# A change to a kernel

A Trainium2 kernel in raw Bass. Each change is traced through the code before it is run; then its result is given, and at the end why.

## The inputs

From the reference program:

~~~python
kernel_name = 'mk_cond_resid_d2_seqx_r4_e79b26'
~~~

The reference program's inputs, by name, type and shape:

~~~text
x: float32 [2, 1024, 256]
cond_1024: float32 [2, 256]
L0_cond_W_in: float32 [256, 256]
L0_cond_b_in: float32 [256]
L0_cond_Wih0: float32 [768, 256]
L0_cond_Whh0: float32 [768, 256]
L0_cond_bih0: float32 [768]
L0_cond_bhh0: float32 [768]
L0_cond_Wih1: float32 [768, 256]
L0_cond_Whh1: float32 [768, 256]
L0_cond_bih1: float32 [768]
L0_cond_bhh1: float32 [768]
L0_cond_W_out: float32 [256, 256]
L0_cond_b_out: float32 [256]
L0_cond_W_gate: float32 [256, 256]
L0_cond_b_gate: float32 [256]
L1_cond_router_W: float32 [512, 8]
L1_cond_router_bias: float32 [8]
L1_cond_w1: float32 [256, 512]
L1_cond_w3: float32 [256, 512]
L1_cond_w2: float32 [512, 256]
L1_cond_W1e: float32 [8, 256, 256]
L1_cond_W2e: float32 [8, 256, 256]
~~~

## The kernel

This version passes the check below. Parts that the changes do not touch are left out, as marked.

~~~python
from contextlib import ExitStack
import concourse.bass as bass
from concourse import mybir
from concourse.alu_op_type import AluOpType as ALU
ACT = mybir.ActivationFunctionType
AX = mybir.AxisListType
F32 = mybir.dt.float32
P = 128
B, T, D = 2, 1024, 256
KT = D // P
NQ = 4
U = D // NQ
UB = U // 32
NGATE = 4
CH = 16
ROWS = CH * B
GROUPS = 6 * [8 * CH] + [7 * CH, 5 * CH, 4 * CH]
LAG = CH + 3
SHORT = 56 * CH
ELT = 4
ROW = 2 + UB * ELT
STEP = B * ROW
HS, E, HE = 512, 8, 256
TB = 512
TG = max(GROUPS) * B
SH = HS // P
UNITS = [("s", i) for i in range(SH)] + [("e", i) for i in range(E)]
def places_biases(t):
    return CH <= t < T - CH
def r_first(l, t):
    s = t + LAG * l
    return s % CH not in ((0, 4, 8, 12) if s >= SHORT else (4, 12))
def projection_pieces(l):
    return {4: 0, 12: 1} if l == 0 else {0: 0, 1: 1}
def mixing_pieces():
    free = [s for s in range(1, GROUPS[0]) if s % CH > 2]
    pieces = [(i, q, kt) for i in range(KT, KT * B * T // TB) for q in range(2) for kt in range(KT)]
    return dict(zip(free, pieces))
class Mixture:
    def __init__(self, first, steps, window):
        self.first, self.end, self.steps, self.window = first, first + steps, steps, window
        self.begin = self.end + LAG + 5
        self.sparse = window >= GROUPS[0]
        self.pieces = range(2 if steps > 5 * CH else 1)
        self.y_done = f"y{KT - 1}{self.pieces[-1]}"
        self.ops = {k: [] for k in ("pe", "act", "dve")}
        self.when, self.value, self.engine = {}, {}, {}
    def add(self, engine, name, waits, issue, beside=False, even=False):
        last = self.ops[engine][-1][0] if self.ops[engine] else -1
        gap = lambda w: 2 if engine == "pe" and self.engine[w] != "pe" else 0 if engine != "pe" and self.engine[w] == "pe" else 1
        h = max([self.when[w] + gap(w) for w in waits] + [last + (0 if beside else 1)])
        while self.busy(engine, h) or even and self.sparse and h % 2:
            h += 1
# ... lines 54 to 57 left out
    def busy(self, engine, h):
        j, part = (h // 2 + self.begin) % CH, h % 2
        if engine == "pe":
            return j in projection_pieces(part ^ 1) or part == 1 and (self.sparse or self.window > 5 * CH and j % 8 != 6)
        if engine == "act":
            return ((j - LAG) if part else j) % CH == 2 or self.sparse and part == 1
        return (j, part) in ((13, 0), (1, 1), (2, 1)) or self.sparse and (j, part) == (14, 0)
    def half(self, name):
        return self.when[name] // self.window
    def total(self, engine, half):
        return sum(1 for n, e in self.engine.items() if e == engine and self.half(n) == half)
    def past_half(self, engine, half):
        mine = [o for o in self.ops[engine] if o[0] // self.window == half]
        late = [k for k, o in enumerate(mine) if any(self.half(w) != half for w in o[2])]
        if late or half == 0:
            k = max(late, default=0)
            return half, k + 1, mine[k][0]
        before = [o for o in self.ops[engine] if o[0] // self.window == half - 1]
        return half - 1, len(before), before[-1][0]
    def past_slot(self, half):
        return max(max(self.past_half(k, half)[2] for k in self.ops), half * self.window) // 2
def gru_moe_kernel(nc, a, out):
    with ExitStack() as ctx:
        def sb(name, *shape):
            return ctx.enter_context(nc.sbuf_tensor(name, list(shape), F32))
        def sem(name):
            return ctx.enter_context(nc.semaphore(name))
        w_in = sb("w_in", P, KT, D)
        w_x = [sb(f"w_x{l}", P, KT, NQ, 3 * U) for l in range(2)]
        w_h = [sb(f"w_h{l}", P, KT, NQ, 3 * U) for l in range(2)]
        biases = [sb(f"biases{l}", P, NGATE * U) for l in range(2)]
        w_out = sb("w_out", P, KT, D)
        w_gate = sb("w_gate", P, KT, D)
        w_r = sb("w_r", P, 2 * KT, 32)
# ... lines 92 to 95 left out
        w_2e = sb("w_2e", P, E, KT, D)
        b_in = sb("b_in", P, KT)
        b_out = sb("b_out", P, KT)
        b_gate = sb("b_gate", P, KT)
        b_r = sb("b_r", P, 1)
        cond = sb("cond", P, KT, B)
        ones = sb("ones", P, ROWS)
        x_t = sb("x_t", P, KT, T * B)
        mixed = sb("mixed", P, KT, T * B + ROWS)
        hist = sb("hist", P, KT, ROWS + T * B)
        w_b = [hist[:, 0, l * NQ * NGATE * U:(l + 1) * NQ * NGATE * U].rearrange("p (q u) -> p q u", q=NQ) for l in range(2)]
        in_bias = sb("in_bias", P, KT, B)
        gate_th = sb("gate_th", P, KT, B)
        gate1 = sb("gate1", P, KT, B)
        b_gate_half = sb("b_gate_half", P, KT)
        r_bias = sb("r_bias", P, B)
        stage = [sb(f"stage{l}", P, KT, ROWS) for l in range(2)]
        cells = [sb(f"cells{l}", P, CH * STEP) for l in range(2)]
        factors = [sb(f"factors{l}", P, STEP) for l in range(2)]
# ... lines 115 to 119 left out
        NB = TG // 32
# ... lines 121 to 139 left out
        banks = [ctx.enter_context(nc.psum_tensor(f"bank{i}", [P, 512], F32)) for i in range(8)]
        r_sums = [[banks[l][:, p * U:(p + 1) * U] for p in range(2)] for l in range(2)]
        sums = [[banks[2 + l][:, p * NGATE * U:(p + 1) * NGATE * U] for p in range(2)] for l in range(2)]
        acc = banks[4][:, :].rearrange("p (m n) -> p m n", m=KT)
        ups = [banks[5 + i][:, :].rearrange("p (m n) -> p m n", n=TG) for i in range(2)]
        SCAN = 2 * 3 * ROWS * UB
        n_scan = [banks[7][:, SCAN + 3 * B * UB * l:SCAN + 3 * B * UB * (l + 1)] for l in range(2)]
        n_first = [banks[7][:, 3 * ROWS * UB * l:3 * ROWS * UB * (l + 1)].rearrange("p (r b e) -> p r b e", b=UB, e=3) for l in range(2)]
        s_ld = sem("s_ld")
        s_xld = [sem(f"s_xld{i}") for i in range(B * T // TB)]
        s_bld = sem("s_bld")
        s_wld = [sem(f"s_wld{l}") for l in range(2)]
        s_mld = sem("s_mld")
        s_set = sem("s_set")
        s_pad = sem("s_pad")
        s_rld = sem("s_rld")
        s_bias = sem("s_bias")
        s_zero = sem("s_zero")
        s_mps = sem("s_mps")
        s_cps = sem("s_cps")
        s_mix = sem("s_mix")
        s_gate = sem("s_gate")
        s_stg = sem("s_stg")
        s_bps = sem("s_bps")
        s_bsb = sem("s_bsb")
        s_x0 = sem("s_x0")
        s_hist = sem("s_hist")
        KINDS = ("r", "pe", "turn", "for_n", "n", "for_h", "h", "pool", "bias", "x", "xn", "go")
        sets = [[{k: sem(f"s_{k}{l}_{p}") for k in KINDS} for p in range(2)] for l in range(2)]
        m_sets = [{k: sem(f"m_{k}_{p}") for k in ("pe", "dve", "act", "out", "go")} for p in range(2)]
        def numbers(semaphores):
            nums = [s.num for s in semaphores.values()]
            assert nums == list(range(nums[0], nums[0] + len(nums)))
            return range(nums[0], nums[0] + len(nums))
        first_loads = [(w_in, "w_in"), (b_in, "b_in"), (cond, "cond"), (w_gate, "w_gate"), (b_gate, "b_gate")]
        gru_loads = [[(w_x[l], f"w_x{l}"), (w_h[l], f"w_h{l}")] for l in range(2)]
        late_loads = [(w_out, "w_out"), (w_1, "w_1"), (w_3, "w_3"), (w_2, "w_2"), (w_1e, "w_1e"), (w_2e, "w_2e"),
                      (b_out, "b_out")]
        NTB = B * T // TB
        def load_x(sp, nb):
            sp.dma_start(x_t[:, :, nb * TB:(nb + 1) * TB], a["x_t"][:, :, nb * TB:(nb + 1) * TB]).then_inc(s_xld[nb], 16)
        def own_rows(j):
            return slice(B * j, B * j + B)
        def cell_part(ap, e):
            return ap.rearrange("p (r x) -> p r x", x=ROW)[:, :, 2 + e::ELT]
        def step_rows(l, j):
            return cells[l][:, j * STEP:(j + 1) * STEP]
        def step_cells(l, j, first=2):
            return cells[l][:, j * STEP + first:(j + 1) * STEP - 2 + first]
        def held(l):
            return cell_part(cells[l][:], 1).rearrange("p r k -> p k r")
        def state_tile(l, j, kt):
            return held(l)[:, kt, 0:B * (j + 1)]
        def schedule(s0, n):
            for s in range(s0, s0 + n):
                yield s, (s if s < T else None), (s - LAG if 0 <= s - LAG < T else None)
        def by_columns(pe, ps, w, x, start, stop):
            for g in range(NQ):
                strip = slice(32 * g, 32 * g + 32)
                mm = pe.matmul(ps[strip], w[:, strip], x, start=start, stop=stop, tile_position=(0, 32 * g),
                               skip_group_check=True)
            return mm
        def by_quarters(pe, ps, w, x, start, stop):
            for g in range(NQ):
                mm = pe.matmul(ps[32 * g:32 * g + 32], w, x, start=start, stop=stop, tile_position=(0, 32 * g),
                               skip_group_check=True)
            return mm
        def feature_tile(w, m):
            return w[:, m * P:(m + 1) * P]
        def mix_input(pe, i, q, kt):
            nb, m = divmod(i, KT)
            if q == kt == 0:
                if m == 0:
                    pe.wait_ge(s_xld[nb], 16)
                if i >= 3:
                    pe.wait_ge(s_mix, B * (i - 2))
            at = TB // 2 * q
            mm = by_columns(pe, banks[4 + i % 3][:, at:at + TB // 2], feature_tile(w_in[:, kt], m),
                            x_t[:, kt, nb * TB + at:nb * TB + at + TB // 2], q == kt == 0, kt == KT - 1)
            if q == 1 and kt == KT - 1:
                mm.then_inc(s_mps, 1)
        def place_biases(pe, l):
            for p in range(2):
                for g in range(NQ):
                    strip = slice(32 * g, 32 * g + 32)
                    pe.matmul(sums[l][p][strip], ones[:, :], w_b[l][:, g, :], start=p == 0, stop=False,
                              tile_position=(0, 32 * g), skip_group_check=True)
                    mm = pe.matmul(r_sums[l][p][strip], ones[:, :], w_b[l][:, g, 2 * U:3 * U], start=p == 0, stop=False,
                                   tile_position=(0, 32 * g), skip_group_check=True)
            mm.then_inc(s_bps, 1)
        def project_all(pe, l, p, kt):
            for g in range(NQ):
                mm = pe.matmul(sums[l][p][32 * g:32 * g + 32, U:], stage[l][:, kt, :], w_x[l][:, kt, g, :],
                               start=False, stop=False, tile_position=(0, 32 * g), skip_group_check=True)
            return mm
        def recur(pe, l, t):
            p, j = t // CH % 2, t % CH
            s = sets[l][p]
            if j:
                pe.wait_ge(s["h"], j)
            elif t >= CH:
                pe.wait_ge(sets[l][1 - p]["h"], CH)
            if j == 0:
                pe.wait_ge(sets[l][1 - p]["xn"], 1)
            if j == CH - 1 and (l == 0 or t < T - 1):
                pe.wait_ge(s["go"], 1)
            if r_first(l, t):
                for kt in range(KT):
                    for g in range(NQ):
                        mm = pe.matmul(r_sums[l][p][32 * g:32 * g + B * (j + 1)], state_tile(l, j, kt), w_h[l][:, kt, g, 2 * U:],
                                       start=False, stop=False, tile_position=(0, 32 * g), skip_group_check=True)
                mm.then_inc(s["r"], 1)
            if j == 3 and places_biases(t):
                pe.wait_ge(s["bias"], 1)
            width = 2 * U if r_first(l, t) else 3 * U
            for kt in range(KT):
                for g in range(NQ):
                    mm = pe.matmul(sums[l][p][32 * g:32 * g + B * (j + 1), 0:width], state_tile(l, j, kt), w_h[l][:, kt, g, 0:width],
                                   start=False, stop=False, tile_position=(0, 32 * g), skip_group_check=True)
            mm.then_inc(s["pe"], 1)
        def project_at(pe, l, s, staged):
            kt = projection_pieces(l)[s % CH]
            p = s // CH % 2
            t = s if l == 0 else s - 1 - LAG
            if kt == 0:
                pe.wait_ge(sets[0][p]["pool"], staged)
                if l == 1 and s // CH == 1:
                    pe.wait_ge(s_wld[1], 16 * len(gru_loads[1]))
                if t >= CH:
                    pe.wait_ge(sets[l][p]["bias"], 1)
            if t >= 0:
                pe.wait_ge(sets[l][p]["turn"], 2 * (t % CH) + 2)
            mm = project_all(pe, l, 1 - p, kt)
            if kt == KT - 1:
                mm.then_inc(sets[l][p]["x"], 1)
        def pe_slots(pe, s0, n, base):
            for s, t0, t1 in schedule(s0, n):
                j = s % CH
                if t0 is not None:
                    recur(pe, 0, t0)
                if s in MIXING:
                    mix_input(pe, *MIXING[s])
                if j in projection_pieces(1) and CH <= s < T + CH:
                    project_at(pe, 1, s, 1)
                mixture_at(pe, "pe", s, 0, base)
                if t1 is not None:
                    recur(pe, 1, t1)
                if j in projection_pieces(0) and s < T - CH:
                    project_at(pe, 0, s, 2)
                mixture_at(pe, "pe", s, 1, base)
        def blocks(ap):
            return ap.rearrange("p (b i) -> p b i", i=32)
        def take_r(v, l, p):
            v.tensor_copy(r_sums[l][p], sums[l][p][:, 2 * U:3 * U])
        def take_n(v, l, p):
            v.transpose(n_second[l][p][:, :, :, 2].rearrange("p i b -> p b i"),
                        blocks(sums[l][p][:, 3 * U:])).then_inc(sets[l][1 - p]["xn"], 1)
        def dve_turn_r(v, l, t):
            p, j = t // CH % 2, t % CH
# ... lines 299 to 305 left out
            if j == CH - 1 and t < T - 1:
                v.wait_ge(s["go"], 1)
            v.transpose(r_pre[l][:].rearrange("p i b -> p b i"), blocks(at)).then_inc(s["turn"], 1)
        def dve_turn_nz(v, l, t):
            p, j = t // CH % 2, t % CH
            s = sets[l][p]
            v.wait_ge(s["pe"], j + 1)
            if j == 0:
                v.wait_ge(sets[l][1 - p]["xn"], 1)
            v.transpose(n_first[l][:, :, :, 2].rearrange("p i b -> p b i"), blocks(sums[l][p][:, 0:U])).then_inc(s["for_n"], 1)
            v.transpose(z_pre[l][:].rearrange("p i b -> p b i"), blocks(sums[l][p][:, U:2 * U])).then_inc(s["turn"], 1)
        def dve_n(v, l, t):
            p, j = t // CH % 2, t % CH
            s = sets[l][p]
            own = own_rows(j)
            v.wait_ge(s["for_n"], 2 * (j + 1))
            v.tensor_tensor_scan(n_scan[l], n_first[l][:, own].rearrange("p i b e -> p (i b e)"),
                                 n_second[l][p][:, own].rearrange("p i b e -> p (i b e)"), 0.0, ALU.mult, ALU.add)\
                .then_inc(s["n"], 1)
        def dve_h(v, l, t):
            p, j = t // CH % 2, t % CH
            s = sets[l][p]
            v.wait_ge(s["for_h"], 2 * (j + 1))
            if j == CH // 2:
                v.wait_ge(s["pool"], 1)
            v.tensor_tensor_scan(step_cells(l, (j + 1) % CH, 0), factors[l][:, 2:], step_cells(l, j), 0.0, ALU.mult, ALU.add)\
                .then_inc(s["h"], 1)
        def dve_slots(v, s0, n, base):
            for s, t0, t1 in schedule(s0, n):
# ... lines 335 to 348 left out
                    if j == 14 and t0 < T - CH:
                        take_n(v, 0, 1 - p)
                mixture_at(v, "dve", s, 0, base)
                if t0 is not None:
                    dve_h(v, 0, t0)
                if t1 is not None:
                    dve_turn_r(v, 1, t1)
                    dve_turn_nz(v, 1, t1)
                if t1 is not None:
                    dve_n(v, 1, t1)
                if CH <= s < T + CH and j == 1:
# ... lines 360 to 364 left out
        def act_r(act, l, t):
            p, j = t // CH % 2, t % CH
            s = sets[l][p]
            own = own_rows(j)
            act.wait_ge(s["turn"], 2 * j + 1)
            if j == CH - 1 and t < T - 1:
                act.wait_ge(s["go"], 1)
            act.activation(n_second[l][p][:, own, :, 0], r_pre[l][:, own], ACT.Tanh, scale=0.5).then_inc(s["for_n"], 1)
        def act_zn(act, l, t):
            p, j = t // CH % 2, t % CH
            s = sets[l][p]
            act.wait_ge(s["turn"], 2 * j + 2)
            act.activation(cell_part(factors[l][:], 2), z_pre[l][:, own_rows(j)], ACT.Tanh, scale=0.5)
            act.wait_ge(s["n"], j + 1)
            n = n_scan[l].rearrange("p (i b e) -> p i b e", i=B, e=3)[:, :, :, 2:]
            to = step_rows(l, j).rearrange("p (i x) -> p i x", x=ROW)[:, :, 2:].rearrange("p i (b e) -> p i b e", e=ELT)[:, :, :, 0::2]
            act.activation(to, n.to_broadcast([P, B, UB, 2]), ACT.Tanh).then_inc(s["for_h"], 1)
            if j == 2 and places_biases(t):
                act.activation(sums[l][1 - p], biases[l][:], ACT.Identity).then_inc(s["bias"], 1)
        def mixed_tanh(act, i, b):
            nb, m = divmod(i, KT)
            if b == 0:
                act.wait_ge(s_mps, i + 1)
            act.activation(mixed[:, m, nb * TB + b:(nb + 1) * TB:B], banks[4 + i % 3][:, b::B], ACT.Tanh,
                           bias=in_bias[:, m, b:b + 1]).then_inc(s_mix, 1)
        def act_slots(act, s0, n, base):
            for s, t0, t1 in schedule(s0, n):
                done = MIXING[s - 1][0] if s - 1 in MIXING and MIXING[s - 1][1:] == (1, KT - 1) else None
                if t0 is not None:
                    act_r(act, 0, t0)
                if t0 is not None:
                    act_zn(act, 0, t0)
                if done is not None:
                    mixed_tanh(act, done, 0)
                mixture_at(act, "act", s, 0, base)
                if t1 is not None:
                    act_r(act, 1, t1)
                    act_zn(act, 1, t1)
                if done is not None:
                    mixed_tanh(act, done, 1)
                mixture_at(act, "act", s, 1, base)
        def pool_await(pool, l, t):
            p, j = t // CH % 2, t % CH
            if j:
                pool.wait_ge(sets[l][p]["h"], j)
            elif t:
                pool.wait_ge(sets[l][1 - p]["go"], 1)
                pool.wait_ge(sets[l][1 - p]["h"], CH)
        def pool_half(pool, l, t):
            p, j = t // CH % 2, t % CH
            pool.tensor_scalar(cell_part(step_rows(l, j), 3), cell_part(step_rows(l, j), 1), 0.5, None, ALU.mult)\
                .then_inc(sets[l][p]["for_h"], 1)
        HALF = ROWS // 2
        def copy_first(pool, to, l):
            pool.tensor_copy(to[:, :, 0:HALF], held(l)[:, :, B:HALF + B])
        def copy_second(pool, to, l, done):
            pool.tensor_copy(to[:, :, HALF:ROWS - B], held(l)[:, :, HALF + B:])
            pool.tensor_copy(to[:, :, ROWS - B:], held(l)[:, :, 0:B]).then_inc(done, 1)
        def gate_history(pool, mix, piece, done):
            kt, b = divmod(piece, B)
            rows = hist[:, kt, ROWS + mix.first * B + b:ROWS + mix.end * B:B]
            gated = pool.tensor_scalar(rows, rows, gate1[:, kt, b:b + 1], None, ALU.mult)
            if piece == KT * B - 1:
                gated.then_inc(done, 1)
        def pool_slots(pool, s0, n, base):
            for s, t0, t1 in schedule(s0, n):
# ... lines 431 to 435 left out
                if t0 is not None:
# ... lines 437 to 439 left out
                    if j == CH // 2:
                        copy_first(pool, stage[1][:], 0)
                    if j == 0:
                        if c % (TB // ROWS) == TB // ROWS - 1 and c < T // CH - 1:
                            pool.wait_ge(s_mix, B * KT * ((c + 1) * ROWS // TB + 1))
                        pool.tensor_copy(stage[0][:], mixed[:, :, bass.ds(base + (c + 1) * ROWS, ROWS)])\
                            .then_inc(sets[0][p]["pool"], 1)
                if t1 is not None:
# ... lines 448 to 452 left out
                    if t1 % CH == 0:
                        now = sets[1][t1 // CH % 2]["pool"]
                        copy_second(pool, hist[:, :, t1 * B:t1 * B + ROWS], 1, now)
                    for mix in mixtures:
                        if 0 <= t1 - mix.end < KT * B:
                            done = sets[1][mix.end // CH % 2]["pool"]
                            if t1 == mix.end:
                                pool.wait_ge(done, 1)
                            gate_history(pool, mix, t1 - mix.end, done)
                if s == T + LAG:
                    pool.wait_ge(sets[1][1]["h"], CH)
                    copy_second(pool, hist[:, :, T * B:T * B + ROWS], 1, s_hist)
                    pool.wait_ge(s_hist, 1)
                    for piece in range(KT * B):
                        gate_history(pool, mixtures[-1], piece, s_hist)
        def sp_slots(sp, s0, n, base):
            for s, t0, t1 in schedule(s0, n):
                for l, t in ((0, t0), (1, t1)):
                    if t is not None and t % CH == 0:
                        p = t // CH % 2
                        now = sets[l][p]
                        sp.wait_ge(now["pe"], 1)
                        sp.wait_ge(now["turn"], 1)
                        sp.wait_ge(now["for_n"], 2)
                        sp.wait_ge(now["for_h"], 2)
                        sp.wait_ge(now["pool"], 2 - l)
                        sp.sem_clear(numbers(sets[l][1 - p]))
                        sp.sem_inc(now["go"], 1)
# ... lines 481 to 484 left out
                for half in range(2):
                    if m != mix.past_slot(half):
                        continue
                    for k in mix.ops:
                        in_set, count, _ = mix.past_half(k, half)
                        sp.wait_ge(m_sets[in_set][k], count)
                    sp.sem_clear(numbers(m_sets[1 - half]))
                    sp.sem_inc(m_sets[half]["go"], 1)
                if m == mix.when[mix.y_done] // 2:
                    wait_for(sp, mix, mix.y_done)
                    sp.dma_start(out[:, :, mix.first * B:mix.end * B], y[:, :, 0:n]).then_inc(m_sets[1]["out"], 16)
                    sp.wait_ge(m_sets[1]["out"], 16)
        mixtures = [Mixture(sum(GROUPS[:g]), n, (GROUPS + GROUPS[-1:])[g + 1]) for g, n in enumerate(GROUPS)]
        def in_window(s):
            for mix in mixtures:
                if mix.begin <= s < mix.begin + mix.window:
                    return mix
        def before(mix):
            return mixtures[mixtures.index(mix) - 1]
        def wait_for(eng, mix, name):
            eng.wait_ge(m_sets[mix.half(name)][mix.engine[name]], mix.value[name])
        def mixture_at(eng, engine, s, part, base):
            mix = in_window(s)
            if mix is None:
                return
            h = (s - mix.begin) * 2 + part
            for at, name, waits, issue in mix.ops[engine]:
                if at != h:
                    continue
                for w in waits:
                    wait_for(eng, mix, w)
                half = h // mix.window
                if name == "out00" and mix is mixtures[0]:
                    eng.wait_ge(s_mld, 16 * (len(late_loads) + NQ))
                    eng.wait_ge(s_mix, B * NTB * KT)
                if name == "out00" and mix is not mixtures[0]:
                    eng.wait_ge(m_sets[1]["dve"], before(mix).value[before(mix).y_done])
                if name == "out00":
                    eng.wait_ge(sets[1][mix.end // CH % 2]["pool"] if mix is not mixtures[-1] else s_hist, 2)
                if mix.value[name] == mix.total(engine, half) and not (mix is mixtures[-1] and half == 1):
                    eng.wait_ge(m_sets[half]["go"], 1)
                issue(eng, mix.first * B).then_inc(m_sets[half][engine], 1)
        def product(ps, w, x, start, stop):
            return lambda pe, col: by_columns(pe, ps, w, x, start, stop)
        TILES = dict(x2=x2, y=y, mid=mid, score_th=score_th, scores=scores, c_all=c_all)
        BLOCKS = dict(by_tok=by_tok, top=top, rest=rest, equal=equal, lead=lead, mask=mask, sel=sel, denom=denom, big=big,
                      recip=recip, tie=tie, comb=comb)
        def views(n):
            cut = {k: t[..., 0:n] for k, t in TILES.items()}
            cut.update((k, t[:, :, 0:n // 32] if k == "by_tok" else t[:, 0:n // 32]) for k, t in BLOCKS.items())
            cut.update(acc=acc[:, :, 0:n], ups=[t[:, :, 0:n] for t in ups], act_t=[t[:, :, 0:n] for t in act_t], hid=[t[:, :, 0:n] for t in hid])
            return cut
        def plan(mix, x2, y, mid, score_th, scores, c_all, by_tok, top, rest, equal, lead, mask, sel, denom, big, recip,
                 tie, comb, acc, ups, act_t, hid):
            TG = mix.steps * B
            TH, NB = TG // len(mix.pieces), TG // 32
            LAST = mix.pieces[-1]
            def tokens(q):
                return slice(TH * q, TH * q + TH)
# ... lines 544 to 587 left out
            def acted(u, m):
                if mix is not mixtures[-1]:
                    return act_t[u % 2][:, m]
                return mixed[:, m, TG * (u - SH):TG * (u - SH + 1)]
            def last_hid(u):
                return f"hid{u}_{LAST}" if UNITS[u][0] == "s" else f"hid{u}_{KT - 1}{LAST}"
# ... lines 594 to 620 left out
            def leader(k, after, values, chosen):
                return [
                    (f"top{k}", after, lambda v, col: v.tensor_reduce(top[:], values, AX.X, ALU.max)),
                    (f"equal{k}", f"top{k}", lambda v, col: v.tensor_tensor(equal[:], values, each(top), ALU.is_equal)),
                    (f"place{k}", f"equal{k}", lambda v, col: v.tensor_tensor(equal[:], equal[:], in_order, ALU.mult)),
                    (f"lead{k}", f"place{k}", lambda v, col: v.tensor_reduce(lead[:], equal[:], AX.X, ALU.max)),
                    (f"chosen{k}", f"lead{k}", lambda v, col: v.tensor_tensor(chosen[:], equal[:], each(lead), ALU.is_equal)),
                ]
            ROUTE = [
                ("s", "score1", lambda v, col: v.tensor_scalar(scores[:, 0], score_th[:], 0.5, 0.5, ALU.mult, ALU.add)),
                ("s_bias", "s", lambda v, col: v.tensor_scalar(scores[:, 1], scores[:, 0], b_r[:, 0:1], None, ALU.add)),
# ... lines 632 to 643 left out
                ("scale", "recip", lambda v, col: v.tensor_tensor(recip[:], recip[:], big[:], ALU.mult)),
# ... lines 645 to 648 left out
            def route(n):
                for name, after, issue in ROUTE[:n]:
                    mix.add("dve", name, (after,), issue)
                del ROUTE[:n]
# ... lines 653 to 686 left out
        for mix in mixtures:
            plan(mix, **views(mix.steps * B))
        MIXING = mixing_pieces()
        END = mixtures[-1].begin + mixtures[-1].window
        def run(eng, slots_of):
            slots_of(eng, 0, END, 0)
        block = ctx.enter_context(nc.Block())
        NSET = 6
        @block.sync
        def _(sp):
            for t, name in first_loads:
                sp.dma_start(t[:], a[name]).then_inc(s_ld, 16)
            sp.wait_ge(s_pad, 2)
            sp.dma_start(w_r[:, :, 0:E], a["w_r"]).then_inc(s_rld, 16)
            load_x(sp, 0)
            for t, name in gru_loads[0]:
                sp.dma_start(t[:], a[name]).then_inc(s_wld[0], 16)
            sp.wait_ge(s_set, 2)
            for l in range(2):
                sp.dma_start(w_b[l][0:1, :, U:NGATE * U], a[f"b_x{l}"]).then_inc(s_bld, 16)
                sp.dma_start(w_b[l][1:2, :, 0:3 * U], a[f"b_h{l}"]).then_inc(s_bld, 16)
            for nb in range(1, NTB):
                load_x(sp, nb)
            for t, name in gru_loads[1]:
                sp.dma_start(t[:], a[name]).then_inc(s_wld[1], 16)
            for t, name in late_loads:
                sp.dma_start(t[:], a[name]).then_inc(s_mld, 16)
            for g in range(NQ):
                sp.dma_start(b_r[32 * g:32 * g + E], a["b_r"]).then_inc(s_mld, 16)
            run(sp, sp_slots)
        @block.tensor
        def _(pe):
            pe.wait_ge(s_ld, 16 * len(first_loads))
            for m in range(KT):
                for kt in range(KT):
                    pe.matmul(banks[0][:, B * m:B * m + B], feature_tile(w_gate[:, kt], m), cond[:, kt, :],
                              start=(kt == 0), stop=(kt == KT - 1))
            pe.wait_ge(s_rld, 16)
            for kt in range(KT):
                mm = by_quarters(pe, banks[1][:, 0:B], w_r[:, KT + kt], cond[:, kt, :], kt == 0, kt == KT - 1)
            mm.then_inc(s_cps, 1)
            for i in range(KT):
                for q in range(2):
                    for kt in range(KT):
                        mix_input(pe, i, q, kt)
            pe.wait_ge(s_bld, 16 * 4)
            pe.wait_ge(s_gate, KT + 1)
            for l in range(2):
                place_biases(pe, l)
            pe.wait_ge(s_bsb, 1)
            pe.wait_ge(s_wld[0], 16 * len(gru_loads[0]))
            pe.wait_ge(s_stg, 1)
            for kt in range(KT):
                mm = project_all(pe, 0, 0, kt)
            mm.then_inc(s_x0, 1)
            run(pe, pe_slots)
        @block.vector
        def _(v):
            v.memset(w_r[:], 0.0).then_inc(s_pad, 1)
            v.memset(b_r[:], 0.0).then_inc(s_pad, 1)
            for l in range(2):
                v.memset(w_b[l][:], 0.0).then_inc(s_set, 1)
            v.memset(ones[:], 1.0).then_inc(s_set, 1)
            for l in range(2):
                v.memset(n_first[l][:, :, :, 0], 0.0)
                v.memset(n_first[l][:, :, :, 1], 0.5)
                for p in range(2):
                    v.memset(n_second[l][p][:, :, :, 1], 0.5)
                v.memset(factors[l][:].rearrange("p (r x) -> p r x", x=ROW)[:, :, 0:2], 0.0)
                v.memset(cell_part(factors[l][:], 0), 0.0)
                v.memset(cell_part(factors[l][:], 1), -1.0)
                last = v.memset(cell_part(factors[l][:], 3), 0.5)
            last.then_inc(s_set, 1)
            v.wait_ge(s_ld, 16 * len(first_loads))
            v.tensor_scalar(b_gate_half[:], b_gate[:], 0.5, None, ALU.mult)
            for b in range(B):
                last = v.tensor_tensor(in_bias[:, :, b], b_in[:], cond[:, :, b], ALU.add)
            last.then_inc(s_bias, 1)
            v.memset(cells[0][:], 0.0).then_inc(s_set, 1)
            for e in range(E):
                v.memset(order[:, e:e + 1], float(E - e))
            v.memset(mixed[:, :, T * B:], 0.0).then_inc(s_set, 1)
            v.wait_ge(s_gate, KT + 1)
            v.tensor_scalar(gate1[:], gate_th[:], 0.5, 1.5, ALU.mult, ALU.add).then_inc(s_bias, 1)
            for l in range(2):
                v.wait_ge(s_bps, l + 1)
                v.tensor_copy(biases[l][:], sums[l][0]).then_inc(s_bsb, 1)
            v.wait_ge(s_x0, 1)
            take_r(v, 0, 0)
            take_n(v, 0, 0)
            run(v, dve_slots)
        @block.scalar
        def _(act):
            act.wait_ge(s_bias, 1)
            act.wait_ge(s_cps, 1)
            for m in range(KT):
                act.activation(gate_th[:, m, :], banks[0][:, B * m:B * m + B], ACT.Tanh, bias=b_gate_half[:, m:m + 1], scale=0.5)\
                   .then_inc(s_gate, 1)
            act.activation(r_bias[:], banks[1][:, 0:B], ACT.Identity, scale=0.5).then_inc(s_gate, 1)
            for i in range(KT):
                for b in range(B):
                    mixed_tanh(act, i, b)
            act.wait_ge(s_gate, KT + 1)
            run(act, act_slots)
        @block.gpsimd
        def _(pool):
            pool.memset(cells[1][:], 0.0).then_inc(s_zero, 1)
            pool.wait_ge(s_zero, 1)
            pool.wait_ge(s_set, NSET)
            pool.wait_ge(s_mix, B * KT)
            pool.tensor_copy(stage[0][:], mixed[:, :, 0:ROWS]).then_inc(s_stg, 1)
            pool.wait_ge(s_bias, 2)
            pool.wait_ge(s_x0, 1)
            run(pool, pool_slots)
def _gate_columns(w, order):
    import numpy as np
    g = w.reshape((3, NQ, U) + w.shape[1:])
    g = np.stack([g[i] for i in order], axis=1)
    return np.moveaxis(g.reshape((NQ, 3 * U) + w.shape[1:]), (0, 1), (-2, -1))
def _state_rows(w):
    return w.reshape((NQ, UB, 32) + w.shape[1:]).swapaxes(1, 2).reshape((P, KT) + w.shape[1:])
def _rows(w):
    return w.reshape((-1, P) + w.shape[1:]).swapaxes(0, 1)
def kernel(**inputs):
# ... lines 811 to 814 left out
    R, Z, N = 0, 1, 2
    tok = lambda v: v.transpose(2, 1, 0).reshape(D, T * B)
    arrays = {
        "x_t": _rows(tok(i["x"])), "cond": _rows(i["cond_1024"].T),
        "w_in": _rows(i["L0_cond_W_in"].T), "b_in": _rows(i["L0_cond_b_in"]),
        "w_out": _state_rows(i["L0_cond_W_out"].T), "b_out": _rows(i["L0_cond_b_out"]),
        "w_gate": _rows(_state_rows(i["L0_cond_W_gate"]).swapaxes(0, 1).reshape(D, D).T),
        "b_gate": _state_rows(i["L0_cond_b_gate"]),
# ... lines 823 to 827 left out
    for l in range(2):
        rows = _state_rows if l else _rows
        arrays[f"w_x{l}"] = rows(_gate_columns(i[f"L0_cond_Wih{l}"], (Z, R, N)))
        arrays[f"w_h{l}"] = _state_rows(_gate_columns(i[f"L0_cond_Whh{l}"], (N, Z, R)))
        arrays[f"b_x{l}"] = _gate_columns(i[f"L0_cond_bih{l}"], (Z, R, N))[None]
        arrays[f"b_h{l}"] = _gate_columns(i[f"L0_cond_bhh{l}"], (N, Z, R))[None]
    arrays = {k: np.ascontiguousarray(v) for k, v in arrays.items()}
    nc = bacc.Bacc("TRN2", target_bir_lowering=False, num_devices=1)
    a = {k: nc.dram_tensor(f"in_{k}", v.shape, F32, kind="ExternalInput").ap() for k, v in arrays.items()}
    out = nc.dram_tensor("out_y", (P, KT, T * B), F32, kind="ExternalOutput").ap()
# ... lines 838 to 842 left out
~~~

## The check

Each version is built for the chip and then run in the instruction-level simulator with its race detector on. The run must end, and the outputs must be finite and agree with the reference within bounds. A version can fail by a data race, a semaphore race, a deadlock, NaN or inf, wrong values, a read of memory that it has not written, or a refusal by the build. The simulator fills memory that was never written with NaN and refuses most reads of bytes that still belong to an earlier tile.

## Change 1, to the kernel above

~~~diff
--- before.py
+++ after.py
@@ -22,6 +22,7 @@
 STEP = B * ROW
 HS, E, HE = 512, 8, 256
 TB = 512
+XB = 2 * ROWS
 TG = max(GROUPS) * B
 SH = HS // P
 UNITS = [("s", i) for i in range(SH)] + [("e", i) for i in range(E)]
@@ -33,8 +34,8 @@
 def projection_pieces(l):
     return {4: 0, 12: 1} if l == 0 else {0: 0, 1: 1}
 def mixing_pieces():
-    free = [s for s in range(1, GROUPS[0]) if s % CH > 2]
-    pieces = [(i, q, kt) for i in range(KT, KT * B * T // TB) for q in range(2) for kt in range(KT)]
+    free = [s for s in range(4, GROUPS[0]) if s % CH > 2]
+    pieces = [(i, q, kt) for i in range(KT * B * T // TB) for q in range(2) for kt in range(KT)]
     return dict(zip(free, pieces))
 class Mixture:
     def __init__(self, first, steps, window):
@@ -100,10 +101,11 @@
         b_r = sb("b_r", P, 1)
         cond = sb("cond", P, KT, B)
         ones = sb("ones", P, ROWS)
+        warm = sb("warm", P, 1)
         x_t = sb("x_t", P, KT, T * B)
         mixed = sb("mixed", P, KT, T * B + ROWS)
         hist = sb("hist", P, KT, ROWS + T * B)
-        w_b = [hist[:, 0, l * NQ * NGATE * U:(l + 1) * NQ * NGATE * U].rearrange("p (q u) -> p q u", q=NQ) for l in range(2)]
+        w_b = [hist[0:2, 0, l * NQ * NGATE * U:(l + 1) * NQ * NGATE * U].rearrange("p (q u) -> p q u", q=NQ) for l in range(2)]
         in_bias = sb("in_bias", P, KT, B)
         gate_th = sb("gate_th", P, KT, B)
         gate1 = sb("gate1", P, KT, B)
@@ -146,13 +148,14 @@
         n_scan = [banks[7][:, SCAN + 3 * B * UB * l:SCAN + 3 * B * UB * (l + 1)] for l in range(2)]
         n_first = [banks[7][:, 3 * ROWS * UB * l:3 * ROWS * UB * (l + 1)].rearrange("p (r b e) -> p r b e", b=UB, e=3) for l in range(2)]
         s_ld = sem("s_ld")
+        s_in = sem("s_in")
+        s_gld = sem("s_gld")
         s_xld = [sem(f"s_xld{i}") for i in range(B * T // TB)]
-        s_bld = sem("s_bld")
+        s_bld = [sem(f"s_bld{l}") for l in range(2)]
         s_wld = [sem(f"s_wld{l}") for l in range(2)]
         s_mld = sem("s_mld")
         s_set = sem("s_set")
         s_pad = sem("s_pad")
-        s_rld = sem("s_rld")
         s_bias = sem("s_bias")
         s_zero = sem("s_zero")
         s_mps = sem("s_mps")
@@ -171,13 +174,15 @@
             nums = [s.num for s in semaphores.values()]
             assert nums == list(range(nums[0], nums[0] + len(nums)))
             return range(nums[0], nums[0] + len(nums))
-        first_loads = [(w_in, "w_in"), (b_in, "b_in"), (cond, "cond"), (w_gate, "w_gate"), (b_gate, "b_gate")]
+        first_loads = [(b_in, "b_in"), (cond, "cond")]
+        gate_loads = [(w_gate, "w_gate"), (b_gate, "b_gate")]
         gru_loads = [[(w_x[l], f"w_x{l}"), (w_h[l], f"w_h{l}")] for l in range(2)]
         late_loads = [(w_out, "w_out"), (w_1, "w_1"), (w_3, "w_3"), (w_2, "w_2"), (w_1e, "w_1e"), (w_2e, "w_2e"),
                       (b_out, "b_out")]
         NTB = B * T // TB
         def load_x(sp, nb):
-            sp.dma_start(x_t[:, :, nb * TB:(nb + 1) * TB], a["x_t"][:, :, nb * TB:(nb + 1) * TB]).then_inc(s_xld[nb], 16)
+            at = slice(nb * TB + (XB if nb == 0 else 0), (nb + 1) * TB)
+            sp.dma_start(x_t[:, :, at], a["x_t"][:, :, at]).then_inc(s_xld[nb], 16)
         def own_rows(j):
             return slice(B * j, B * j + B)
         def cell_part(ap, e):
@@ -206,27 +211,61 @@
             return mm
         def feature_tile(w, m):
             return w[:, m * P:(m + 1) * P]
+        def mix_first(pe):
+            for m in range(KT):
+                for kt in range(KT):
+                    mm = by_columns(pe, banks[4 + m][:, 0:XB], feature_tile(w_in[:, kt], m), x_t[:, kt, 0:XB], kt == 0, kt == KT - 1)
+                mm.then_inc(s_mps, 1)
         def mix_input(pe, i, q, kt):
             nb, m = divmod(i, KT)
             if q == kt == 0:
                 if m == 0:
                     pe.wait_ge(s_xld[nb], 16)
-                if i >= 3:
-                    pe.wait_ge(s_mix, B * (i - 2))
-            at = TB // 2 * q
-            mm = by_columns(pe, banks[4 + i % 3][:, at:at + TB // 2], feature_tile(w_in[:, kt], m),
-                            x_t[:, kt, nb * TB + at:nb * TB + at + TB // 2], q == kt == 0, kt == KT - 1)
+                if i == 2:
+                    pe.wait_ge(s_gate, KT + 1)
+                else:
+                    pe.wait_ge(s_mix, B * KT + max(0, B * (i - 2)))
+            first = XB if nb == 0 else 0
+            n = (TB - first) // 2
+            at = first + n * q
+            mm = by_columns(pe, banks[4 + i % 3][:, at:at + n], feature_tile(w_in[:, kt], m),
+                            x_t[:, kt, nb * TB + at:nb * TB + at + n], q == kt == 0, kt == KT - 1)
             if q == 1 and kt == KT - 1:
                 mm.then_inc(s_mps, 1)
         def place_biases(pe, l):
             for p in range(2):
                 for g in range(NQ):
                     strip = slice(32 * g, 32 * g + 32)
-                    pe.matmul(sums[l][p][strip], ones[:, :], w_b[l][:, g, :], start=p == 0, stop=False,
+                    pe.matmul(sums[l][p][strip], ones[0:2, :], w_b[l][:, g, :], start=p == 0, stop=False,
                               tile_position=(0, 32 * g), skip_group_check=True)
-                    mm = pe.matmul(r_sums[l][p][strip], ones[:, :], w_b[l][:, g, 2 * U:3 * U], start=p == 0, stop=False,
+                    mm = pe.matmul(r_sums[l][p][strip], ones[0:2, :], w_b[l][:, g, 2 * U:3 * U], start=p == 0, stop=False,
                                    tile_position=(0, 32 * g), skip_group_check=True)
             mm.then_inc(s_bps, 1)
+        def keep_biases(v, l):
+            v.wait_ge(s_bps, l + 1)
+            v.tensor_copy(biases[l][:], sums[l][0]).then_inc(s_bsb, 1)
+        def gate_products(pe):
+            pe.wait_ge(s_gld, 16 * (len(gate_loads) + 1))
+            for m in range(KT):
+                for kt in range(KT):
+                    pe.matmul(banks[6][:, B * m:B * m + B], feature_tile(w_gate[:, kt], m), cond[:, kt, :],
+                              start=(m == kt == 0), stop=(kt == KT - 1), skip_group_check=True)
+            for kt in range(KT):
+                mm = by_quarters(pe, banks[6][:, B * KT:B * KT + B], w_r[:, KT + kt], cond[:, kt, :], False, kt == KT - 1)
+            mm.then_inc(s_cps, 1)
+        def half_gate_bias(v):
+            v.wait_ge(s_gld, 16 * (len(gate_loads) + 1))
+            v.tensor_scalar(b_gate_half[:], b_gate[:], 0.5, None, ALU.mult).then_inc(s_bias, 1)
+        def gate_tanh(act):
+            act.wait_ge(s_bias, 2)
+            act.wait_ge(s_cps, 1)
+            for m in range(KT):
+                act.activation(gate_th[:, m, :], banks[6][:, B * m:B * m + B], ACT.Tanh, bias=b_gate_half[:, m:m + 1], scale=0.5)\
+                   .then_inc(s_gate, 1)
+            act.activation(r_bias[:], banks[6][:, B * KT:B * KT + B], ACT.Identity, scale=0.5).then_inc(s_gate, 1)
+        def whole_gate(v):
+            v.wait_ge(s_gate, KT + 1)
+            v.tensor_scalar(gate1[:], gate_th[:], 0.5, 1.5, ALU.mult, ALU.add).then_inc(s_bias, 1)
         def project_all(pe, l, p, kt):
             for g in range(NQ):
                 mm = pe.matmul(sums[l][p][32 * g:32 * g + 32, U:], stage[l][:, kt, :], w_x[l][:, kt, g, :],
@@ -265,6 +304,7 @@
                 pe.wait_ge(sets[0][p]["pool"], staged)
                 if l == 1 and s // CH == 1:
                     pe.wait_ge(s_wld[1], 16 * len(gru_loads[1]))
+                    pe.wait_ge(s_bsb, 2)
                 if t >= CH:
                     pe.wait_ge(sets[l][p]["bias"], 1)
             if t >= 0:
@@ -277,8 +317,13 @@
                 j = s % CH
                 if t0 is not None:
                     recur(pe, 0, t0)
+                if s == 1:
+                    pe.wait_ge(s_bld[1], 16)
+                    place_biases(pe, 1)
                 if s in MIXING:
                     mix_input(pe, *MIXING[s])
+                if s == 5:
+                    gate_products(pe)
                 if j in projection_pieces(1) and CH <= s < T + CH:
                     project_at(pe, 1, s, 1)
                 mixture_at(pe, "pe", s, 0, base)
@@ -349,6 +394,12 @@
                     if j == 14 and t0 < T - CH:
                         take_n(v, 0, 1 - p)
                 mixture_at(v, "dve", s, 0, base)
+                if s == 2:
+                    keep_biases(v, 1)
+                if s == 4:
+                    half_gate_bias(v)
+                if s == 7:
+                    whole_gate(v)
                 if t0 is not None:
                     dve_h(v, 0, t0)
                 if t1 is not None:
@@ -381,11 +432,16 @@
             act.activation(to, n.to_broadcast([P, B, UB, 2]), ACT.Tanh).then_inc(s["for_h"], 1)
             if j == 2 and places_biases(t):
                 act.activation(sums[l][1 - p], biases[l][:], ACT.Identity).then_inc(s["bias"], 1)
+        def first_tanh(act, m, b):
+            if b == 0:
+                act.wait_ge(s_mps, m + 1)
+            act.activation(mixed[:, m, b:XB:B], banks[4 + m][:, b:XB:B], ACT.Tanh, bias=in_bias[:, m, b:b + 1]).then_inc(s_mix, 1)
         def mixed_tanh(act, i, b):
             nb, m = divmod(i, KT)
+            first = XB if nb == 0 else 0
             if b == 0:
-                act.wait_ge(s_mps, i + 1)
-            act.activation(mixed[:, m, nb * TB + b:(nb + 1) * TB:B], banks[4 + i % 3][:, b::B], ACT.Tanh,
+                act.wait_ge(s_mps, KT + i + 1)
+            act.activation(mixed[:, m, nb * TB + first + b:(nb + 1) * TB:B], banks[4 + i % 3][:, first + b::B], ACT.Tanh,
                            bias=in_bias[:, m, b:b + 1]).then_inc(s_mix, 1)
         def act_slots(act, s0, n, base):
             for s, t0, t1 in schedule(s0, n):
@@ -394,6 +450,8 @@
                     act_r(act, 0, t0)
                 if t0 is not None:
                     act_zn(act, 0, t0)
+                if s == 6:
+                    gate_tanh(act)
                 if done is not None:
                     mixed_tanh(act, done, 0)
                 mixture_at(act, "act", s, 0, base)
@@ -440,8 +498,8 @@
                     if j == CH // 2:
                         copy_first(pool, stage[1][:], 0)
                     if j == 0:
-                        if c % (TB // ROWS) == TB // ROWS - 1 and c < T // CH - 1:
-                            pool.wait_ge(s_mix, B * KT * ((c + 1) * ROWS // TB + 1))
+                        if c == XB // ROWS - 1 or c % (TB // ROWS) == TB // ROWS - 1 and c < T // CH - 1:
+                            pool.wait_ge(s_mix, B * KT * ((c + 1) * ROWS // TB + 2))
                         pool.tensor_copy(stage[0][:], mixed[:, :, bass.ds(base + (c + 1) * ROWS, ROWS)])\
                             .then_inc(sets[0][p]["pool"], 1)
                 if t1 is not None:
@@ -457,6 +515,8 @@
                         if 0 <= t1 - mix.end < KT * B:
                             done = sets[1][mix.end // CH % 2]["pool"]
                             if t1 == mix.end:
+                                if mix is mixtures[0]:
+                                    pool.wait_ge(s_bias, 3)
                                 pool.wait_ge(done, 1)
                             gate_history(pool, mix, t1 - mix.end, done)
                 if s == T + LAG:
@@ -516,7 +576,7 @@
                 half = h // mix.window
                 if name == "out00" and mix is mixtures[0]:
                     eng.wait_ge(s_mld, 16 * (len(late_loads) + NQ))
-                    eng.wait_ge(s_mix, B * NTB * KT)
+                    eng.wait_ge(s_mix, B * (NTB + 1) * KT)
                 if name == "out00" and mix is not mixtures[0]:
                     eng.wait_ge(m_sets[1]["dve"], before(mix).value[before(mix).y_done])
                 if name == "out00":
@@ -691,24 +751,25 @@
         def run(eng, slots_of):
             slots_of(eng, 0, END, 0)
         block = ctx.enter_context(nc.Block())
-        NSET = 6
+        NSET = 4
         @block.sync
         def _(sp):
+            sp.dma_start(x_t[:, :, 0:XB], a["x_t"][:, :, 0:XB]).then_inc(s_in, 16)
+            sp.dma_start(w_in[:], a["w_in"]).then_inc(s_in, 16)
             for t, name in first_loads:
                 sp.dma_start(t[:], a[name]).then_inc(s_ld, 16)
+            for l in range(2):
+                sp.dma_start(w_b[l], a[f"b{l}"]).then_inc(s_bld[l], 16)
+            sp.wait_ge(s_wld[0], 16 * len(gru_loads[0]))
+            load_x(sp, 0)
+            for t, name in gate_loads:
+                sp.dma_start(t[:], a[name]).then_inc(s_gld, 16)
             sp.wait_ge(s_pad, 2)
-            sp.dma_start(w_r[:, :, 0:E], a["w_r"]).then_inc(s_rld, 16)
-            load_x(sp, 0)
-            for t, name in gru_loads[0]:
-                sp.dma_start(t[:], a[name]).then_inc(s_wld[0], 16)
-            sp.wait_ge(s_set, 2)
-            for l in range(2):
-                sp.dma_start(w_b[l][0:1, :, U:NGATE * U], a[f"b_x{l}"]).then_inc(s_bld, 16)
-                sp.dma_start(w_b[l][1:2, :, 0:3 * U], a[f"b_h{l}"]).then_inc(s_bld, 16)
+            sp.dma_start(w_r[:, :, 0:E], a["w_r"]).then_inc(s_gld, 16)
+            for t, name in gru_loads[1]:
+                sp.dma_start(t[:], a[name]).then_inc(s_wld[1], 16)
             for nb in range(1, NTB):
                 load_x(sp, nb)
-            for t, name in gru_loads[1]:
-                sp.dma_start(t[:], a[name]).then_inc(s_wld[1], 16)
             for t, name in late_loads:
                 sp.dma_start(t[:], a[name]).then_inc(s_mld, 16)
             for g in range(NQ):
@@ -716,23 +777,11 @@
             run(sp, sp_slots)
         @block.tensor
         def _(pe):
-            pe.wait_ge(s_ld, 16 * len(first_loads))
-            for m in range(KT):
-                for kt in range(KT):
-                    pe.matmul(banks[0][:, B * m:B * m + B], feature_tile(w_gate[:, kt], m), cond[:, kt, :],
-                              start=(kt == 0), stop=(kt == KT - 1))
-            pe.wait_ge(s_rld, 16)
-            for kt in range(KT):
-                mm = by_quarters(pe, banks[1][:, 0:B], w_r[:, KT + kt], cond[:, kt, :], kt == 0, kt == KT - 1)
-            mm.then_inc(s_cps, 1)
-            for i in range(KT):
-                for q in range(2):
-                    for kt in range(KT):
-                        mix_input(pe, i, q, kt)
-            pe.wait_ge(s_bld, 16 * 4)
-            pe.wait_ge(s_gate, KT + 1)
-            for l in range(2):
-                place_biases(pe, l)
+            pe.wait_ge(s_set, NSET)
+            pe.wait_ge(s_in, 16 * 2)
+            mix_first(pe)
+            pe.wait_ge(s_bld[0], 16)
+            place_biases(pe, 0)
             pe.wait_ge(s_bsb, 1)
             pe.wait_ge(s_wld[0], 16 * len(gru_loads[0]))
             pe.wait_ge(s_stg, 1)
@@ -742,10 +791,6 @@
             run(pe, pe_slots)
         @block.vector
         def _(v):
-            v.memset(w_r[:], 0.0).then_inc(s_pad, 1)
-            v.memset(b_r[:], 0.0).then_inc(s_pad, 1)
-            for l in range(2):
-                v.memset(w_b[l][:], 0.0).then_inc(s_set, 1)
             v.memset(ones[:], 1.0).then_inc(s_set, 1)
             for l in range(2):
                 v.memset(n_first[l][:, :, :, 0], 0.0)
@@ -757,36 +802,31 @@
                 v.memset(cell_part(factors[l][:], 1), -1.0)
                 last = v.memset(cell_part(factors[l][:], 3), 0.5)
             last.then_inc(s_set, 1)
+            v.memset(cells[0][:], 0.0).then_inc(s_set, 1)
+            v.memset(mixed[:, :, T * B:], 0.0).then_inc(s_set, 1)
             v.wait_ge(s_ld, 16 * len(first_loads))
-            v.tensor_scalar(b_gate_half[:], b_gate[:], 0.5, None, ALU.mult)
             for b in range(B):
                 last = v.tensor_tensor(in_bias[:, :, b], b_in[:], cond[:, :, b], ALU.add)
             last.then_inc(s_bias, 1)
-            v.memset(cells[0][:], 0.0).then_inc(s_set, 1)
+            v.memset(w_r[:], 0.0).then_inc(s_pad, 1)
+            v.memset(b_r[:], 0.0).then_inc(s_pad, 1)
             for e in range(E):
                 v.memset(order[:, e:e + 1], float(E - e))
-            v.memset(mixed[:, :, T * B:], 0.0).then_inc(s_set, 1)
-            v.wait_ge(s_gate, KT + 1)
-            v.tensor_scalar(gate1[:], gate_th[:], 0.5, 1.5, ALU.mult, ALU.add).then_inc(s_bias, 1)
-            for l in range(2):
-                v.wait_ge(s_bps, l + 1)
-                v.tensor_copy(biases[l][:], sums[l][0]).then_inc(s_bsb, 1)
+            keep_biases(v, 0)
             v.wait_ge(s_x0, 1)
             take_r(v, 0, 0)
             take_n(v, 0, 0)
             run(v, dve_slots)
         @block.scalar
         def _(act):
+            for t, name in gru_loads[0]:
+                act.dma_start(t[:], a[name]).then_inc(s_wld[0], 16)
+            act.wait_ge(s_set, 1)
+            act.activation(warm[:], ones[:, 0:1], ACT.Tanh)
             act.wait_ge(s_bias, 1)
-            act.wait_ge(s_cps, 1)
             for m in range(KT):
-                act.activation(gate_th[:, m, :], banks[0][:, B * m:B * m + B], ACT.Tanh, bias=b_gate_half[:, m:m + 1], scale=0.5)\
-                   .then_inc(s_gate, 1)
-            act.activation(r_bias[:], banks[1][:, 0:B], ACT.Identity, scale=0.5).then_inc(s_gate, 1)
-            for i in range(KT):
                 for b in range(B):
-                    mixed_tanh(act, i, b)
-            act.wait_ge(s_gate, KT + 1)
+                    first_tanh(act, m, b)
             run(act, act_slots)
         @block.gpsimd
         def _(pool):
@@ -795,7 +835,6 @@
             pool.wait_ge(s_set, NSET)
             pool.wait_ge(s_mix, B * KT)
             pool.tensor_copy(stage[0][:], mixed[:, :, 0:ROWS]).then_inc(s_stg, 1)
-            pool.wait_ge(s_bias, 2)
             pool.wait_ge(s_x0, 1)
             run(pool, pool_slots)
 def _gate_columns(w, order):
@@ -829,8 +868,9 @@
         rows = _state_rows if l else _rows
         arrays[f"w_x{l}"] = rows(_gate_columns(i[f"L0_cond_Wih{l}"], (Z, R, N)))
         arrays[f"w_h{l}"] = _state_rows(_gate_columns(i[f"L0_cond_Whh{l}"], (N, Z, R)))
-        arrays[f"b_x{l}"] = _gate_columns(i[f"L0_cond_bih{l}"], (Z, R, N))[None]
-        arrays[f"b_h{l}"] = _gate_columns(i[f"L0_cond_bhh{l}"], (N, Z, R))[None]
+        b_x = _gate_columns(i[f"L0_cond_bih{l}"], (Z, R, N))
+        b_h = _gate_columns(i[f"L0_cond_bhh{l}"], (N, Z, R))
+        arrays[f"b{l}"] = np.stack([np.pad(b_x, ((0, 0), (U, 0))), np.pad(b_h, ((0, 0), (0, U)))])
     arrays = {k: np.ascontiguousarray(v) for k, v in arrays.items()}
     nc = bacc.Bacc("TRN2", target_bir_lowering=False, num_devices=1)
     a = {k: nc.dram_tensor(f"in_{k}", v.shape, F32, kind="ExternalInput").ap() for k, v in arrays.items()}
~~~

### Trace

1. Hunks in order.
- `XB = 2 * ROWS` = 64. `mixing_pieces` starts at s=4 and includes i=0,1.
- `warm` is new. `w_b` shrinks to two partitions of `hist`.
- Semaphores `s_in` and `s_gld` are new, `s_bld` splits in two, `s_rld` goes. Load lists split. `load_x(0)` skips 64 columns.
- `mix_first`, new `mix_input` waits and widths, `place_biases` with K=2.
- Helpers for biases and gate (gate now in bank 6); an `s_bsb` wait in `project_at`.
- Hooks in the PE slots (s=1, 5), DVE slots (2, 4, 7), ACT slots (6).
- `first_tanh`, `mixed_tanh` offsets, pool waits, `out00` count, `NSET = 4`, prologues, host array `b{l}`.

2. Is `s_set` still counted right? DVE increments at `ones`, the last `factors` memset, `cells[0]` and the pad of `mixed`: four, equal to `NSET`. ACT's `wait_ge(s_set, 1)` needs only `ones`, the first increment from one engine in order. `warm` is written once and never read. The count closes.

3. Prologue on PE. `s_in` counts two DMAs and is waited at 32, so `x_t[:, :, 0:64]` and `w_in` have landed. `mix_first` writes banks 4 and 5, columns 0:64, with `start` at kt=0 per strip. `s_mps` becomes 2. ACT's `first_tanh` waits `m + 1` after `s_bias` 1, and `s_mix` becomes 4. The pool's `wait_ge(s_mix, B * KT)` = 4 covers both chunks 0 and 1.

4. New bias data: does it match? `_gate_columns` on a vector gives (4, 192). Padding U=64 left for `b_x` and right for `b_h`, stacked, gives (2, 4, 256); `w_b[l]` is 2 x 4 x 256. The old DMAs wrote `U:NGATE*U` and `0:3*U` of the same two rows, the rest zero. So `ones[0:2, :]` gives the same sum with K=2. Output is 32 partitions, row start 0, column tile 32g, agreeing with `tile_position=(0, 32 * g)`. In each strip p=0 starts the bank and p=1 uses disjoint columns with clear bits, as the Trainium skill's PSUM page allows.

5. Did something need `hist` zeroed on the other 126 partitions? The old memset covered only kt=0, so kt=1 was never initialised. Printed reads are `gate_history` rows from ROWS upward, filled by pool copies. `w_b[1]` is read by PE at s=1, and the first printed `hist` write is at t1=0, s=19. The pool's waits on `h` by then follow PE steps after s=1. No overlap. Part of the pool body is left out.

6. Layer-1 biases. PE at s=1 waits `s_bld[1]` and writes banks 3 and 1. DVE at s=2 waits `s_bps` 2 and copies bank 3. PE's next write there is `project_at(1, 16)`: kt=0 and `s // CH == 1`, so it meets `pe.wait_ge(s_bsb, 2)`. That wait orders the bank. ACT reads `biases[1]` first at t1=18, after PE results following that wait.

7. Mixing schedule. Free slots are 4–15, 19–31, 35–41 for 32 pieces. i=0 occupies 4–7, i=1 8–11, i=2 12–15, i=3 19–22, i=6 31 and 35–37, i=7 38–41. For nb=0 the halves are n=(512-64)/2=224 at columns 64 and 288; otherwise 256 at 0 and 256. `start` only at q=kt=0 clears the bank's bits, so q=1 overwrites. Waits: i=0,1 need `s_mix` 4 (`first_tanh` finished); i=3 (bank 4) needs 6, after i=0; i=4 needs 8, after i=1; i=5 needs 10, after i=2; i=7 needs 14, after i=4. i=2 (bank 6) waits `s_gate` 3 instead. Each bank's previous reader is covered.

8. `mixed_tanh` waits `KT + i + 1`: 3 for i=0, 10 for i=7, against 2+8 increments. Output `mixed[:, m, 64+b:512:2]` and input `[:, 64+b::2]` both hold 224 elements. Total `s_mix` is 4+16=20, equal to `B * (NTB + 1) * KT` at `out00`.

9. Pool chunks. c=0 copies 32:64, already covered. c=1 (s=16) copies 64:96, wait 4*(0+2)=8, met by ACT at s=12. c=15 waits 12 (i=3), c=31 waits 16 (i=5), c=47 waits 20 (i=7), and c=63 reads the memset pad. Every wait names the right last tile.

10. Gate in bank 6. `start=(m == kt == 0)` is true once, over 128 partitions; columns 2:4 and 4:6 then find clear bits and overwrite first, add second. `s_gld` is waited at 48, for `w_gate`, `b_gate` and `w_r`. The zero columns of `w_r` precede the DMA through `s_pad` 2. `cond`: PE has no `s_ld` wait now. However `s_bsb` 1 comes from DVE after `v.wait_ge(s_ld, ...)`, so the load is ordered before s=5.

11. Can the hooks cycle? DVE s=2 needs PE s=1, which needs h of step 0. DVE s=4 needs only DMAs. PE s=5 needs DMAs. ACT s=6 needs DVE s=4 and PE s=5. DVE s=7 needs ACT s=6. PE s=12 needs ACT s=6. Every edge points backwards in slots. SP's queue waits `s_wld[0]`, issued by ACT first thing, and `s_pad`, which needs only `s_ld`. No cycle.

12. Removed waits. ACT's `act.wait_ge(s_gate, KT + 1)` guarded its own `r_bias` before later use as a bias. PE waits `s_gate` 3 before i=2, and ACT at s=16 waits `s_mps` of i=2, so the write is complete long before the mixture. The pool's `s_bias` 2 becomes `wait_ge(s_bias, 3)` at t1=128, before `gate1` is first read; DVE's three `s_bias` increments are in order and ACT's wait for 2 follows `b_gate_half`. The `order` memsets are followed by DVE increments that later chains pass through.

13. Space and names: `warm` is one word per partition; the total cannot be formed, as several allocations are left out. `a["b0"]`, `a["b1"]` come from the host arrays.

14. Weighing: no fault stands. The riskiest new access is PE's i=2 write into bank 6 after ACT's gate reads, closed by `pe.wait_ge(s_gate, KT + 1)`. Residual risk lies in the left-out parts of `plan`, `dve_slots` and `pool_slots`. The forecast is a pass.

Verdict before the run: it passes the check (chance of passing: 87 in 100).

### Result

The version passed the check.

## Why change 1 passed

A near version failed with a semaphore race:

~~~text
SemaphoreRace: PE (I-1114) waits for semaphore $107 s_bld >= 16, which can be met by SP (I-56) (incremented it to 16) and also by SP (I-57) (incremented it to 32): on hardware the wait may pass after either.
~~~

From that version to this one:

~~~diff
--- before.py
+++ after.py
@@ -152,5 +152,5 @@
         s_gld = sem("s_gld")
         s_xld = [sem(f"s_xld{i}") for i in range(B * T // TB)]
-        s_bld = sem("s_bld")
+        s_bld = [sem(f"s_bld{l}") for l in range(2)]
         s_wld = [sem(f"s_wld{l}") for l in range(2)]
         s_mld = sem("s_mld")
@@ -319,5 +319,5 @@
                     recur(pe, 0, t0)
                 if s == 1:
-                    pe.wait_ge(s_bld, 16 * 2)
+                    pe.wait_ge(s_bld[1], 16)
                     place_biases(pe, 1)
                 if s in MIXING:
@@ -760,5 +760,5 @@
                 sp.dma_start(t[:], a[name]).then_inc(s_ld, 16)
             for l in range(2):
-                sp.dma_start(w_b[l], a[f"b{l}"]).then_inc(s_bld, 16)
+                sp.dma_start(w_b[l], a[f"b{l}"]).then_inc(s_bld[l], 16)
             sp.wait_ge(s_wld[0], 16 * len(gru_loads[0]))
             load_x(sp, 0)
@@ -781,5 +781,5 @@
             pe.wait_ge(s_in, 16 * 2)
             mix_first(pe)
-            pe.wait_ge(s_bld, 16)
+            pe.wait_ge(s_bld[0], 16)
             place_biases(pe, 0)
             pe.wait_ge(s_bsb, 1)
~~~

The place where the near version broke is the bias load. SP issues `sp.dma_start(w_b[l], a[f"b{l}"])` for l=0 and l=1 back to back with no wait between them. PE needs the first in its prologue, before `place_biases(pe, 0)`, and the second only at s=1.

In the near version both DMAs incremented one `s_bld`, and PE waited for 16. The message names that wait (I-1114) and says SP's I-56 or I-57 could meet it; they are likely the DMAs for l=0 and l=1. PE could then multiply by `w_b[0]` before it had landed. The other wait, `16 * 2`, was the full total, and the message does not name it.

Here `s_bld = [sem(f"s_bld{l}") for l in range(2)]` gives each DMA its own semaphore. `pe.wait_ge(s_bld[0], 16)` and `pe.wait_ge(s_bld[1], 16)` are each met by one DMA's full 16.

The deciding rule is in the message and in the Trainium skill's DMA page: DMAs in flight need not complete in order, and shared increments can fill a partial count early. The original kernel also shared `s_bld`, among four DMAs, but waited once for the whole `16 * 4`. The other new DMA counts are full totals too: `s_in` 32, `s_ld` 32, `s_gld` 48.

The trace in hindsight. The forecast was right. The bank, `s_mix`, `s_mps` and slot counts in steps 7 to 9 recount correctly. What was missed is the risk that the near version exposes: step 6 notes that "PE at s=1 waits `s_bld[1]`" and step 1 that `s_bld` splits, but no step asks whether one wait could be met by the other DMA. The prologue's `s_bld[0]` wait is not tested at all, though step 3 does check that `s_in` is waited at its full 32.

Steps 5 and 12 rest partly on left-out lines: the pool's other `hist` writes, and the readers of `r_bias` and `order`. The pass settles those for the simulator only; no run on a chip is shown.

To carry over. When a change makes a consumer wait for the first of several DMAs in flight instead of all of them, check that each such wait has a semaphore that only its own DMA increments, or one whose increments that the wait does not count are ordered after the wait or after the increments that it counts.
